# A change to a kernel

A Trainium2 kernel in Tile. Each change is traced through the code before it is run; then its result is given, and at the end why.

## The inputs

From the reference program:

~~~python
kernel_name = 'mk_gnn_resnorm_d1_gnn_r8_db2771'
_drawn_inputs = setup_inputs
def setup_inputs(seed: int=0):
    np.random.seed(seed)
    _w = jnp.asarray
    def _rec_inputs():
        import jax
        import jax.numpy as jnp
        _gk = jax.random.key(seed)
        x = -0.000202 + 1 * jax.random.normal(jax.random.fold_in(_gk, 1), (6250, 128), jnp.float32)
        _s = jax.random.randint(jax.random.fold_in(_gk, 2), (100000,), 0, 6250, jnp.int32)
        _d = jax.random.randint(jax.random.fold_in(_gk, 3), (100000,), 0, 6250, jnp.int32)
        _loop = jnp.arange(6250, dtype=jnp.int32)
        src = jnp.concatenate([_s, _d, _loop])
        dst = jnp.concatenate([_d, _s, _loop])
        _o = jnp.argsort(dst, stable=True)
        src = src[_o]
        dst = dst[_o]
        edge_attr_128 = -6.47781e-05 + 0.999943 * jax.random.normal(jax.random.fold_in(_gk, 11), (206250, 128), jnp.float32)
        return (x, src, dst, edge_attr_128)
    x, src, dst, edge_attr_128 = _rec_inputs()
    def _L0_gnn_setup():
        import jax, jax.numpy as jnp
        import numpy as np
        N_NODES = 6250
        N_EDGES = 200000
        DIM_H = 128
        N_HEADS = 8
        OUT_DIM = DIM_H // N_HEADS
        key = jax.random.key(seed)
        ks = jax.random.split(key, 7)
        scale = 1.0 / np.sqrt(DIM_H)
        return {'h': jax.random.normal(ks[0], (N_NODES, DIM_H), dtype=jnp.float32), 'edge_attr': jax.random.normal(ks[1], (N_EDGES, DIM_H), dtype=jnp.float32), 'WQ': jax.random.normal(ks[2], (DIM_H, DIM_H), dtype=jnp.float32) * scale, 'WK': jax.random.normal(ks[3], (DIM_H, DIM_H), dtype=jnp.float32) * scale, 'WV': jax.random.normal(ks[4], (DIM_H, DIM_H), dtype=jnp.float32) * scale, 'WE': jax.random.normal(ks[5], (DIM_H, DIM_H), dtype=jnp.float32) * scale, 'edge_index': jax.random.randint(ks[6], (2, N_EDGES), 0, N_NODES, dtype=jnp.int64)}
    _L0_gnn_all = _L0_gnn_setup()
    _L0_gnn_in = {k: v for k, v in _L0_gnn_all.items() if k in ('WQ', 'WK', 'WV', 'WE')}
    del _L0_gnn_all
    return {'x': x, 'src': src, 'dst': dst, 'edge_attr_128': edge_attr_128, 'L0_gnn_WQ': _L0_gnn_in['WQ'], 'L0_gnn_WK': _L0_gnn_in['WK'], 'L0_gnn_WV': _L0_gnn_in['WV'], 'L0_gnn_WE': _L0_gnn_in['WE']}
def setup_inputs(seed=0):
    import zlib
    import numpy as np
    out = dict(_drawn_inputs(seed))
    spreads = {}
    factors = {}
    for name, (base, spread) in spreads.items():
        noise = np.random.default_rng([zlib.crc32(name.encode()), seed]).standard_normal(out[name].shape)
        drawn = base * np.exp(spread * noise) if base else spread * noise
        out[name] = jnp.asarray(drawn.astype(out[name].dtype))
    for name, factor in factors.items():
        out[name] = (out[name] * factor).astype(out[name].dtype)
    return out
~~~

## The kernel

This version passes the check below. Parts that the changes do not touch are left out, as marked.

~~~python
from contextlib import ExitStack
import concourse.bass as bass
import concourse.tile as tile
from concourse import mybir
from concourse.bass import ds
from concourse._compat import with_exitstack
F32 = mybir.dt.float32
I32 = mybir.dt.int32
BF16 = mybir.dt.bfloat16
U8 = mybir.dt.uint8
AF = mybir.ActivationFunctionType
ALU = mybir.AluOpType
AX = mybir.AxisListType
P = 128
N, E, D, H, DH = 6250, 206250, 128, 8, 16
NT = (E + P - 1) // P
EPAD = NT * P
B = 4
G = 4
HW = 64
HALF = 16
DRIFT = 24
LEFT, RIGHT = 43, 128
XC = LEFT + N + RIGHT
MW = D + H
CH = 8
GB = 13
XB = 12
LOCK = XB + 6
STEP = 3
GLEAD = 2
OHB = 3
TAIL = 8
NX = 7
LAST = NT - TAIL
QL = N // P
HEAD = 132
NG = (NT + G - 1) // G
AHEAD = 2
EB = 6
SLAG = 2
WT = 8
RC = 16
NJ = (NT + WT - 1) // WT
QW = 42
QP = 3
QROWS = QP * QW
QLOOK = 3
QREG = 16
COL0 = 26
COLP = (11, 5)
COLN = 8
COLV = 6
COLL = 8
RING = 4096
SUMS = 8
XT_AT = RING + P
NB = (N + P - 1) // P
def cut_batches():
    out, t = [], 0
    while t < NT:
        k = B
        if t >= NT - TAIL:
            k = 2 if NT - t > 3 else 1
        out.append(range(t, t + k))
        t += k
    return out
def column_tiles():
    batches = cut_batches()
    at = (COL0 + k * COLP[0] // COLP[1] for k in range(len(batches)))
    return [batches[b][-1] for b in at if b < len(batches) and batches[b][-1] < NT - TAIL - 4 * B]
def pair_of(t):
    return (t // (2 * G), t // G % 2) if t < LAST else (NT, 1)
def pair_start(k):
    return (2 * k * G * N + NT // 2) // NT - DRIFT
def window_start(t):
    k, half = pair_of(t)
    return QL * P + HW if k == NT else pair_start(k) + HALF * half
def q_built(j):
    return min(NB, (j * N // NJ + 3 * P - 1) // P)
@with_exitstack
def edge_attention(ctx: ExitStack, tc: tile.TileContext, x, xT, srcT, srcC, dstT, dstB, dst0, bnd, lo, eaT,
                   wq, wkv, we, out, kv, qtab, qs, relD):
    nc = tc.nc
    cp = ctx.enter_context(tc.tile_pool(name="const", bufs=1))
    xz = cp.tile([P, XC, 2], F32, name="xz")
    xT_sb = xz[:, :, 0]
    C0 = min(NT, HEAD)
    src_sb = [cp.tile([P, C0], I32, name="src0"), cp.tile([P, max(1, NT - C0)], I32, name="src1")]
    nc.sync.dma_start(src_sb[0], srcT[:, :C0])
    wkv_sb = cp.tile([D, 2 * D], F32, name="wkv_sb")
    nc.scalar.dma_start(wkv_sb, wkv)
    wq_sb = cp.tile([D, D], F32, name="wq_sb")
    we_sb = cp.tile([D, D], F32, name="we_sb")
    nc.scalar.dma_start(we_sb, we)
    nc.scalar.dma_start(wq_sb, wq)
    dst_sb = cp.tile([P, NT], I32, name="dst_sb")
    rel = dst_sb.bitcast(F32)
    ones = cp.tile([P, 1], F32, name="ones")
    nc.vector.memset(ones, 1.0)
    iota_f = cp.tile([P, P], F32, name="iota_f")
    shift = cp.tile([P, 3 * P], F32, name="shift")
    ident = cp.tile([P, P], F32, name="ident")
    onehots = [cp.tile([P, 2, B, P], F32, name=f"onehot{i}") for i in range(OHB)]
    cnt_i = cp.tile([1, 1], I32, name="cnt_i")
    batches = cut_batches()
    nbat = len(batches)
    col_batches = [t // B for t in column_tiles()]
    col_half = (len(col_batches) + 1) // 2
    col_at = cp.tile([col_half, 2, P], I32, name="col_at")
    def src_col(t):
        return src_sb[0][:, t:t + 1] if t < C0 else src_sb[1][:, t - C0:t - C0 + 1]
    with ExitStack() as fast:
        ip = fast.enter_context(tc.tile_pool(name="init", bufs=1))
        ep = fast.enter_context(tc.tile_pool(name="edges", bufs=EB))
        cuts = [XC * i // NX for i in range(NX + 1)]
        for i, (a, b) in enumerate(zip(cuts, cuts[1:])):
            st = ep.tile([P, CH * P], F32, name="ea")
            nc.sync.dma_start(st[:, :b - a], xT[:, a:b])
            if i % 2:
                nc.vector.tensor_copy(xT_sb[:, a:b], st[:, :b - a])
            else:
                nc.scalar.copy(xT_sb[:, a:b], st[:, :b - a])
        nc.scalar.dma_start(dst_sb[:, :C0], dstT[:, :C0])
        lo_sb = ip.tile([P, NG], I32, name="lo_sb")
        nc.scalar.dma_start(lo_sb, lo)
        io_i = ip.tile([P, 3 * P], I32, name="io_i")
        nc.gpsimd.iota(io_i, pattern=[[1, 3 * P]], base=-P, channel_multiplier=-1)
        io2 = ip.tile([P, P], I32, name="io2")
        nc.gpsimd.iota(io2, pattern=[[1, P]], base=0, channel_multiplier=0)
        nc.vector.tensor_scalar(shift[:HW], io_i[:HW], 0, None, op0=ALU.is_equal)
        nc.vector.tensor_scalar(shift[HW:], io_i[HW:], HALF - HW, None, op0=ALU.is_equal)
        nc.vector.tensor_scalar(ident, io_i[:, P:2 * P], 0, None, op0=ALU.is_equal)
        for h in range(2):
            for tl in onehots:
                nc.vector.memset(tl[:, h, :, HW - HW * h:P - HW * h], 0.0)
        nc.vector.tensor_copy(iota_f, io2)
        dB_sb = [ip.tile([P, WT * P], I32, name="dB_sb", bufs=1)]
        nc.scalar.dma_start(dB_sb[0][:min(P, NJ)], dstB[:min(P, NJ)])
        bnd_c = ip.tile([P, (NJ + P - 1) // P], I32, name="bnd_c")
        nc.scalar.dma_start(bnd_c, bnd[1:].rearrange("o (g p) -> p (o g)", p=P))
        starts = ip.tile([1, NJ], I32, name="starts")
        nc.scalar.dma_start(starts, dst0)
        bnd_r = ip.tile([1, NJ], I32, name="bnd_r")
        nc.scalar.dma_start(bnd_r, bnd[:1, :NJ])
        nc.vector.tensor_tensor(starts, starts, bnd_r, op=ALU.min)
        nc.vector.tensor_scalar(starts, starts, QP, None, op0=ALU.mult)
        third = ip.tile([P, 1], I32, name="third")
        nc.gpsimd.iota(third, pattern=[[0, 1]], base=0, channel_multiplier=21846)
        nc.vector.tensor_scalar(third, third, 16, None, op0=ALU.arith_shift_right)
        node = ip.tile([P, 1], F32, name="node")
        nc.vector.tensor_copy(node, third)
        cn = ip.tile([P, 16], F32, name="cn")
        nc.vector.memset(cn, 0.0)
        counts = []
        def count(rows, cl, vals, hi):
            nc.vector.tensor_scalar(cl, vals, 0.0, float(hi), op0=ALU.max, op1=ALU.min)
            nc.vector.tensor_tensor(cl, cl, vals, op=ALU.is_equal)
            nc.vector.tensor_reduce(cn[:rows, len(counts):len(counts) + 1], cl, axis=AX.X, op=ALU.add)
            counts.append(rows)
        def from_window(i):
            a, k = i * P, min(P, NJ - i * P)
            if i == len(dB_sb):
                dB_sb.append(ip.tile([P, WT * P], I32, name="dB_sb", bufs=1))
                nc.sync.dma_start(dB_sb[i][:k], dstB[a:a + k])
            d = dB_sb[i]
            w = ip.tile([P, 1], F32, name="wq0", bufs=2)
            nc.vector.tensor_tensor(w[:k], d[:k, :1], bnd_c[:k, i:i + 1], op=ALU.min)
            r = ip.tile([P, WT * P], BF16, name="relq", bufs=1)
            nc.vector.tensor_scalar(r[:k], d[:k], w[:k], None, op0=ALU.subtract)
            nc.sync.dma_start(relD[a:a + k], r[:k])
            cl = ep.tile([P, CH * P], F32, name="ea")
            count(k, cl[:k], r[:k], QW - 1)
        def relative(a, b):
            while a < b:
                g = a // G
                if a % G or b - a < G:
                    e = min(b, (g + 1) * G)
                    nc.vector.tensor_tensor(rel[:, a:e], dst_sb[:, a:e],
                                            lo_sb[:, g:g + 1].to_broadcast([P, e - a]), op=ALU.subtract)
                else:
                    e = b - (b - a) % G
                    k = (e - a) // G
                    nc.vector.tensor_tensor(
                        rel[:, a:e].rearrange("p (g t) -> p g t", t=G),
                        dst_sb[:, a:e].rearrange("p (g t) -> p g t", t=G),
                        lo_sb[:, g:g + k, None].to_broadcast([P, k, G]), op=ALU.subtract)
                a = e
        relative(0, C0)
        def late_loads():
            if NT > C0:
                nc.sync.dma_start(src_sb[1], srcT[:, C0:])
                nc.sync.dma_start(dst_sb[:, C0:], dstT[:, C0:])
        def count_inside():
            W = 4 * 2 * D
            for a in range(0, NT, W):
                e = min(NT, a + W)
                cl = ep.tile([P, CH * P], F32, name="ea")[:, :e - a]
                count(P, cl, rel[:, a:e], HW - 1)
            nc.vector.tensor_reduce(cn[:, :1], cn, axis=AX.X, op=ALU.add)
            pc = psT.tile([1, 1], F32, name="pc", tag="oT")
            nc.tensor.matmul(pc, cn[:, :1], ones, start=True, stop=True)
            nc.vector.tensor_copy(cnt_i, pc)
        gp = fast.enter_context(tc.tile_pool(name="gather", bufs=GB))
        wp = fast.enter_context(tc.tile_pool(name="work", bufs=3))
        sp = fast.enter_context(tc.tile_pool(name="sums", bufs=7))
        psE = fast.enter_context(tc.tile_pool(name="psE", bufs=1, space=bass.MemoryType.PSUM))
        psQ = fast.enter_context(tc.tile_pool(name="psQ", bufs=1, space=bass.MemoryType.PSUM))
        psT = fast.enter_context(tc.tile_pool(name="psT", bufs=2, space=bass.MemoryType.PSUM))
        psA = fast.enter_context(tc.tile_pool(name="psA", bufs=2, space=bass.MemoryType.PSUM))
        psX = fast.enter_context(tc.tile_pool(name="psX", bufs=1, space=bass.MemoryType.PSUM))
        iota_p = psX.tile([P, HW], F32, name="iota_p")
        exp_p = psX.tile([P, B, H], F32, name="exp_p")
        nc.vector.tensor_copy(iota_p, iota_f[:, :HW])
        def pair_bank(i, name, shape):
            pool, tag = ((psE, "eps"), (psT, "oT"), (psQ, "qps"), (psT, "oT"))[i % 4]
            return pool.tile(shape, F32, name=name, tag=tag)
        KB = 4
        def table(b0):
            st = ep.tile([P, CH * P], F32, name="ea").rearrange("p (k f) -> p k f", k=KB)
            blocks = range(b0, min(NB, b0 + KB))
            for b in blocks:
                n = min(P, N - b * P)
                ps = pair_bank(b, "kvacc", [P, 2 * D])
                made = nc.tensor.matmul(ps[:n], xT_sb[:, LEFT + b * P:LEFT + b * P + n], wkv_sb,
                                        start=True, stop=True)
                if b % 2:
                    nc.vector.tensor_copy(st[:n, b - b0, :], ps[:n])
                else:
                    nc.scalar.copy(st[:n, b - b0, :], ps[:n])
            full = [b for b in blocks if (b + 1) * P <= N]
            if full:
                nc.sync.dma_start(
                    kv[b0 * P:(b0 + len(full)) * P].rearrange("(b p) f -> p b f", p=P),
                    st[:, :len(full), :])
            if len(full) < len(blocks):
                b = blocks[-1]
                nc.sync.dma_start(kv[b * P:N], st[:N - b * P, b - b0, :])
            return made
        manual = []
        xbs, stores, norms, pending, ready, finished, loaded_x = {}, [], [], [], [], [], set()
        built, qwork, loaded, regs, rels = [], [], {}, [], {}
        def q_rows(q):
            n = min(P, N - q * P)
            ps = psT.tile([P, D], F32, name="qrows", tag="oT")
            nc.tensor.matmul(ps[:n], xT_sb[:, LEFT + q * P:LEFT + q * P + n], wq_sb, start=True, stop=True)
            yield ps
            st = wp.tile([P, QP, D], BF16, name="qst", bufs=2)
            r1 = wp.tile([P, D], F32, name="qr1", bufs=2)
            yield nc.vector.tensor_copy(st[:n, 0, :], ps[:n])
            yield nc.vector.tensor_tensor(r1[:n], ps[:n], st[:n, 0, :], op=ALU.subtract)
            yield nc.vector.tensor_copy(st[:n, 1, :], r1[:n])
            yield nc.vector.tensor_tensor(st[:n, 2, :], r1[:n], st[:n, 1, :], op=ALU.subtract)
            nc.sync.dma_start(qs[q * P * QP:(q * P + n) * QP].rearrange("(p s) f -> p s f", s=QP), st[:n])
            built.append(q)
        def build_q(until, now):
            while qwork or (now and len(built) < until):
                if not qwork:
                    qwork.append(q_rows(len(built)))
                if next(qwork[0], None) is None:
                    qwork.pop()
                if not now:
                    break
        def load_q(j):
            if j >= NJ or j in loaded:
                return
            if j % QREG == 0:
                regs[:] = nc.values_load_multi_w_load_instructions(
                    starts[0:1, j:min(NJ, j + QREG)], engines=(mybir.EngineType.SP,),
                    min_val=0, max_val=(N - QW) * QP,
                    skip_runtime_bounds_check_because="starts are bounded by bnd")[1]
            loaded[j] = wp.tile([QROWS, D], BF16, name="qw", bufs=QLOOK + 2)
            nc.sync.dma_start(loaded[j], qs[ds(regs[j % QREG], QROWS), :])
        def load_rel(c):
            if c in rels or c * RC >= NT:
                return
            n = min(RC, NT - c * RC) * P
            rels[c] = wp.tile([QROWS, RC * P], BF16, name="relb", bufs=2)
            nc.sync.dma_start(rels[c][:, :n], relD.rearrange("j e -> (j e)")[None, c * RC * P:c * RC * P + n]
                              .to_broadcast([QROWS, n]))
        chunks, aggs, sums, st8, expanded = {}, {}, {}, {}, {}
        ohs, ohTs = {}, {}
        def load_chunk(c):
            if c in chunks or c * CH >= NT:
                return
            n = min(CH, NT - c * CH) * P
            tl = ep.tile([P, CH * P], F32, name="ea")
            nc.sync.dma_start(tl[:, :n], eaT[:, c * CH * P:c * CH * P + n])
            chunks[c] = tl
        def ea_tiles(t, n):
            load_chunk(t // CH)
            j = t % CH * P
            return chunks[t // CH][:, j:j + n * P]
        def lag(b):
            return max(STEP, 12 - (b - LOCK) // 16)
        col_tiles, xz_bytes = {}, xz.rearrange("p n z -> p (n z)").bitcast(U8)
        used = [0]
        copied, projected = [0, 0], []
        runs = P // COLN
        kinds = [range(runs - COLV), range(runs - COLV, runs)]
        ahead = [None, None]
        def addresses(v):
            k, j = divmod(copied[v], len(kinds[v]))
            if k >= len(col_batches):
                return None
            j = kinds[v][j] * COLN
            return nc.values_load_multi_w_load_instructions(
                col_at[k % col_half:k % col_half + 1, k // col_half, j:j + COLN],
                engines=((mybir.EngineType.Activation, mybir.EngineType.DVE)[v],),
                min_val=XT_AT + 8 * LEFT - 4, max_val=XT_AT + 8 * (LEFT + N - 1),
                skip_runtime_bounds_check_because="edges name nodes")[1]
        def columns(b, v, most=runs):
            mine = kinds[v]
            due = int((b - COL0 + COLL) * len(mine) * COLP[1] / COLP[0] + 1e-6)
            while most and copied[v] < min(due, len(col_batches) * len(mine)):
                k, j = divmod(copied[v], len(mine))
                at = ahead[v] or addresses(v)
                copied[v] += 1
                ahead[v] = addresses(v)
                most -= 1
                if k not in col_tiles:
                    col_tiles[k] = wp.tile([P, P], F32, name="xcol", bufs=5)
                to, j = col_tiles[k].bitcast(U8), mine[j] * COLN
                if v:
                    for c in range(0, COLN, 2):
                        nc.vector.tensor_tensor(to[:, 4 * (j + c):4 * (j + c) + 8], xz_bytes[:, ds(at[c] - XT_AT, 8)],
                                                xz_bytes[:, ds(at[c + 1] - XT_AT, 8)], op=ALU.bitwise_or)
                else:
                    for c in range(COLN):
                        nc.scalar.copy(to[:, 4 * (j + c):4 * (j + c) + 4], xz_bytes[:, ds(at[c] - XT_AT, 4)])
        def project_columns(b):
            if b not in col_batches:
                return
            g = gathered[b]
            k = col_batches.index(b)
            pk = psT.tile([P, 2 * D], F32, name="colkv", tag="oT")
            nc.tensor.matmul(pk, col_tiles.pop(k), wkv_sb, start=True, stop=True)
            projected.append((g, pk))
        def place_columns():
            while projected:
                g, pk = projected.pop()
                nc.scalar.copy(g[:, B - 1, :], pk)
        def gather(b, made=None):
            rows, f = (x, D) if b < XB else (kv, 2 * D)
            g = gp.tile([P, B, 2 * D], F32, name="kvrows")
            for i, t in enumerate(batches[b]):
                if b in col_batches and i == B - 1:
                    continue
                k = min(P, (E - t * P + 63) // 64 * 64)
                if k < P:
                    nc.vector.memset(g[k:, i, :], 0.0)
                ins = nc.gpsimd.indirect_dma_start(
                    out=g[:k, i, :f], out_offset=None, in_=rows,
                    in_offset=bass.IndirectOffsetOnAxis(ap=src_col(t)[:k], axis=0))
                if i == 0 and b >= LOCK:
                    made = expanded[b - lag(b)]
                if i == 0 and made is not None:
                    tc.add_manual_dep(ins.ins, made.ins.name,
                                      mybir.DependencyInfo(mybir.DependencyClass.Sync, mybir.DependencyReason.DATA),
                                      reason="gathers keep to TensorE's pace")
            return g
        def project(g, n):
            pt = psT.tile([P, B, P], F32, name="xtps", tag="oT")
            for i in range(n):
                nc.tensor.transpose(pt[:, i, :], g[:, i, :D], ident)
            xgT = wp.tile([P, B, P], F32, name="xgT", tag="kq", bufs=2)
            nc.scalar.copy(xgT[:, :n], pt[:, :n])
            for i in range(0, n, 2):
                k = min(2, n - i)
                pk = pair_bank(i // 2, "kvps", [P, 2, 2 * D])
                for j in range(k):
                    nc.tensor.matmul(pk[:, j, :], xgT[:, i + j, :], wkv_sb, start=True, stop=True)
                nc.scalar.copy(g[:, i:i + k, :], pk[:, :k, :])
        def pairs(b):
            return 2 if b % 2 == 0 and b + 1 < nbat and batches[b + 1][-1] < LAST else 1
        def stage_0(b):
# ... lines 377 to 389 left out
            else:
                nc.vector.tensor_tensor(base, iota_p[:, None, :].to_broadcast([P, n, HW]),
                                        rel[:, t0:t0 + n, None].to_broadcast([P, n, HW]), op=ALU.is_equal)
            for i in range(k):
                ohs[b + i] = oh[:, h + i]
        def stage_0t(b):
            if b in ohTs:
                return
            t0, n, k = batches[b][0], len(batches[b]), pairs(b)
            ohT = wp.tile([QROWS, 2 * B * P], BF16, name="onehotT", bufs=3)
            e0 = t0 % RC * P
            w = n * P if k == 1 else 2 * B * P
            nc.vector.tensor_scalar(ohT[:, :w], rels[t0 // RC][:, e0:e0 + w], node[:QROWS], None,
                                    op0=ALU.is_equal)
            for i in range(k):
                ohTs[b + i] = ohT[:, i * B * P:i * B * P + n * P]
        def stage_a(b, g):
            t0, n = batches[b][0], len(batches[b])
            if b < XB:
                project(g, n)
            ohT = ohTs.pop(b)
            pq = psQ.tile([P, B, D], F32, name="qps")
            for i in range(n):
                expanded[b] = nc.tensor.matmul(pq[:, i, :], ohT[:, i * P:i * P + P], loaded[t0 // WT],
                                               start=True, stop=True)
            pe = psE.tile([P, B, D], F32, name="eps")
            ea = ea_tiles(t0, n)
            for i in range(n):
                nc.tensor.matmul(pe[:, i, :], ea[:, i * P:i * P + P], we_sb, start=True, stop=True)
            st8[b] = [n, g, pq, pe]
        def stage_b(b):
            n, g, pq, pe = st8[b]
            t0 = wp.tile([P, B, D], F32, name="kq", bufs=2)
            nc.vector.tensor_tensor(t0[:, :n], g[:, :n, :D], pq[:, :n], op=ALU.mult)
            yield
            t1 = wp.tile([P, B, D], F32, name="kqe", bufs=2)
            nc.vector.tensor_tensor(t1[:, :n], t0[:, :n], pe[:, :n], op=ALU.mult)
            yield
            sc = wp.tile([P, B, H], F32, name="sc")
            nc.vector.tensor_reduce(sc[:, :n], t1[:, :n].rearrange("p b (h d) -> p b h d", h=H),
                                    axis=AX.X, op=ALU.add)
            yield
            nc.vector.tensor_scalar(sc[:, :n], sc[:, :n], -20.0, 20.0, op0=ALU.max, op1=ALU.min)
            st8[b] = [n, g, sc]
        def weigh(b):
            n, g, sc = st8[b]
            nc.scalar.activation(exp_p[:, :n], sc[:, :n], AF.Exp, scale=0.25)
            m = wp.tile([P, B, MW], F32, name="msg")
            nc.scalar.activation(m[:, :n, D:], sc[:, :n], AF.Exp, scale=0.25)
            st8[b] = [n, g, m]
        def windows(q):
            return [(k, pair_start(k) - q * P) for k in range(min(NT, LAST + 2 * G - 1) // (2 * G))
                    if -HW - HALF < pair_start(k) - q * P < P]
        def add_windows(ps, q, first, stop):
            parts = windows(q)
            for i, (k, s) in enumerate(parts):
                nc.tensor.matmul(ps, shift[:, P - s:2 * P - s], sums[k // 2][:, k % 2],
                                 start=first and i == 0, stop=stop and i == len(parts) - 1)
        fins = {}
        def finish(q):
            ps = psT.tile([P, MW], F32, name="finps", tag="oT")
            add_windows(ps, q, True, True)
            if q % 2 == 0:
                fins[q] = sp.tile([P, 2, MW], F32, name="fin", bufs=2)
            fin = fins[q - q % 2]
            nc.scalar.copy(fin[:, q % 2], ps)
            if q % 2:
                q -= 1
                pending.append(layernorm(nc, sp, fins.pop(q), xbs.pop(q), out, q, 2, stores))
        def messages(b):
            n, g, m = st8[b]
            nc.vector.tensor_tensor(
                m[:, :n, :D].rearrange("p b (h d) -> p b h d", h=H),
                g[:, :n, D:].rearrange("p b (h d) -> p b h d", h=H),
                exp_p[:, :n, :, None].to_broadcast([P, n, H, DH]), op=ALU.mult)
        def stage_c(b):
            (n, g, m), oh = st8.pop(b), ohs.pop(b)
            for i in range(n):
                t = batches[b][i]
                k, half = pair_of(t)
                q = t * N // NT // P
                if q % 2 == 0 and q < NB and q not in loaded_x:
                    loaded_x.add(q)
                    xbs[q] = load_x(nc, sp, x, q, min(2, NB - q))
                final = k == NT
                u = k if final else k // 2
                first = u not in aggs
                if first:
                    aggs[u] = psA.tile([P, 2, MW], F32, name="agg")
# ... lines 479 to 481 left out
                nc.tensor.matmul(aggs[u][:, 0 if final else k % 2], oh[:, i, :], m[:, i, :],
                                 start=not final and t % (2 * G) == 0, stop=tail)
                if tail and final:
                    norms.extend(pending)
                    pending.clear()
                    while norms:
                        fill()
                    norms.append(layernorm(nc, sp, aggs.pop(u)[:, :1], xbs.pop(QL), out, QL, 1, stores))
                elif tail and (k % 2 == 1 or t == LAST - 1):
                    sums[u] = sp.tile([P, 2, MW], F32, name="sum", bufs=SUMS)
                    nc.scalar.copy(sums[u][:, :k % 2 + 1], aggs.pop(u)[:, :k % 2 + 1])
                    while len(finished) < QL and all(v // 2 <= u for v, _ in windows(len(finished))):
                        ready.append(len(finished))
                        finished.append(u)
        gathered = {b: gather(b) for b in range(2)}
        for b0 in range(0, NB, KB):
            made = table(b0)
            if b0 < 4 * KB:
                a = XC * b0 // (4 * KB)
                nc.vector.memset(xz[:, a:XC * (b0 + KB) // (4 * KB), 1], 0.0)
            if b0 == 2 * KB:
                load_chunk(0)
            for b in range(len(gathered), min(XB, nbat)):
                if (b - 2 if b < 5 else b) * KB > b0:
                    break
                gathered[b] = gather(b, made=made)
        assert len(gathered) == min(XB, nbat)
        from_window(0)
        build_q(q_built(QLOOK + 2), True)
        nc.sync.dma_start(col_at, srcC.rearrange("(h p) e -> p h e", h=2))
        nc.vector.tensor_scalar(col_at, col_at, 8, XT_AT + 8 * LEFT, op0=ALU.mult, op1=ALU.add)
        odd = col_at[:, :, (runs - COLV) * COLN:].rearrange("k h (c z) -> k h c z", z=2)[:, :, :, 1]
        nc.vector.tensor_scalar(odd, odd, 4, None, op0=ALU.subtract)
        load_rel(0)
        for j in range(QLOOK):
            load_q(j)
        def fill():
            if qwork:
                build_q(0, False)
            elif norms and next(norms[0], None) is None:
                norms.pop(0)
        held = []
        for b in range(nbat + 3):
            if b >= XB and not manual:
                manual.append(fast.enter_context(tc.manual_schedule()))
            held += [(b + SLAG, store) for store in stores]
            stores.clear()
            if held and (held[0][0] <= b or b >= nbat):
                held.pop(0)[1]()
            if b < nbat:
                load_chunk(batches[b][0] // CH + EB - 3)
                load_rel(batches[b][0] // RC + 1)
                load_q(batches[b][0] // WT + QLOOK)
                g = gathered.pop(b)
                if b == min(XB, nbat - 1):
                    late_loads()
                if b == min(XB + 8, nbat - 1):
                    relative(C0, NT)
                if b == 14:
                    from_window(1)
                if b == 0:
                    stage_0t(0)
                stage_a(b, g)
                if b + GLEAD < nbat and b + GLEAD not in gathered:
                    gathered[b + GLEAD] = gather(b + GLEAD)
            norms.extend(pending)
            pending.clear()
            for _ in range(len(ready) if b >= nbat - 2 else 1):
                if ready:
                    finish(ready.pop(0))
            steps = stage_b(b - 1) if 0 <= b - 1 < nbat else iter(())
            next(steps, None)
            if b < nbat:
                stage_0(b)
            fill()
            next(steps, None)
            if b + 1 < nbat:
                stage_0t(b + 1)
            if b < nbat:
                columns(b, 1, 1)
            fill()
            next(steps, None)
            if b < nbat:
                columns(b, 1, 1)
            if 0 <= b - 2 < nbat:
                messages(b - 2)
            if b < nbat:
                columns(b, 1)
            fill()
            next(steps, None)
# ... lines 572 to 599 left out
def any_order(ctx, tc, x, xT_sb, srcT, dstT, eaT, wq_sb, we_sb, iota_f, out, kv, qtab):
    nc = tc.nc
    ap = ctx.enter_context(tc.tile_pool(name="any", bufs=1))
    lp = ctx.enter_context(tc.tile_pool(name="anyl", bufs=2))
    ps1 = ctx.enter_context(tc.tile_pool(name="anyps", bufs=2, space=bass.MemoryType.PSUM))
    for b in range(NB):
        n = min(P, N - b * P)
        ps = ps1.tile([P, D], F32, name="qtps")
        nc.tensor.matmul(ps[:n], xT_sb[:, LEFT + b * P:LEFT + b * P + n], wq_sb, start=True, stop=True)
        st = lp.tile([P, D], F32, name="qts")
        nc.scalar.copy(st[:n], ps[:n])
        nc.sync.dma_start(qtab[b * P:b * P + n], st[:n])
    acc = ap.tile([P, NB, MW], F32, name="acc")
    nc.vector.memset(acc, 0.0)
    with tc.For_i(0, NT, 1) as t:
        ea = lp.tile([P, P], F32, name="aea")
        nc.sync.dma_start(ea, eaT[:, ds(t * P, P)])
        si = lp.tile([P, 1], I32, name="asi")
        nc.sync.dma_start(si, srcT[:, ds(t, 1)])
        di = lp.tile([P, 1], I32, name="adi")
        nc.sync.dma_start(di, dstT[:, ds(t, 1)])
        df = lp.tile([P, 1], F32, name="adf")
        nc.vector.tensor_copy(df, di)
        qi = lp.tile([P, 1], I32, name="aqi")
        nc.vector.tensor_scalar(qi, df, 0.0, None, op0=ALU.max)
        g = lp.tile([P, 2 * D], F32, name="ag")
        nc.gpsimd.indirect_dma_start(out=g[:], out_offset=None, in_=kv,
                                     in_offset=bass.IndirectOffsetOnAxis(ap=si[:, 0:1], axis=0))
        gq = lp.tile([P, D], F32, name="agq")
        nc.gpsimd.indirect_dma_start(out=gq[:], out_offset=None, in_=qtab,
                                     in_offset=bass.IndirectOffsetOnAxis(ap=qi[:, 0:1], axis=0))
        pe = ps1.tile([P, D], F32, name="aeps")
        nc.tensor.matmul(pe, ea, we_sb, start=True, stop=True)
        nc.vector.tensor_tensor(gq, gq, g[:, :D], op=ALU.mult)
        nc.vector.tensor_tensor(gq, gq, pe, op=ALU.mult)
        sc = lp.tile([P, H], F32, name="asc")
        nc.vector.tensor_reduce(sc, gq.rearrange("p (h d) -> p h d", h=H), axis=AX.X, op=ALU.add)
        nc.vector.tensor_scalar(sc, sc, -20.0, 20.0, op0=ALU.max, op1=ALU.min)
        m = lp.tile([P, MW], F32, name="amsg")
# ... lines 639 to 642 left out
        dq = lp.tile([P, NB], F32, name="adq")
        nc.vector.tensor_scalar(dq, iota_f[:, :NB], -float(P), df, op0=ALU.mult, op1=ALU.add)
        oh = lp.tile([P, NB, P], F32, name="aoh", bufs=1)
        nc.vector.tensor_tensor(oh, iota_f[:, None, :].to_broadcast([P, NB, P]),
                                dq[:, :, None].to_broadcast([P, NB, P]), op=ALU.is_equal)
        for b0 in range(0, NB, 3):
            k = min(3, NB - b0)
            pa = ps1.tile([P, 3, MW], F32, name="aagg")
# ... lines 651 to 658 left out
def load_x(nc, sp, x, q, k):
    n = min(P, N - q * P)
    xb = sp.tile([P, k, D], F32, name="xb", bufs=2)
    nc.sync.dma_start(xb[:n], x[q * P:q * P + (k - 1) * P + n].rearrange("(b p) f -> p b f", p=n))
    return xb
def layernorm(nc, sp, agg, xb, out, q, k, stores):
    n = min(P, N - q * P)
    def new(name, *w):
        return sp.tile([P, k, *w], F32, name=name, bufs=2)
    rz, h, st, mv, v, y, vh, w = (new(*a) for a in (
        ("rz", H), ("h", D), ("st", 6), ("mv", 2), ("v", 1), ("y", 1), ("vh", 1), ("w", 1)))
# ... lines 670 to 692 left out
def kernel(x, src, dst, edge_attr_128, L0_gnn_WQ, L0_gnn_WK, L0_gnn_WV, L0_gnn_WE):
# ... lines 694 to 697 left out
    src, dst, ea = np.asarray(src), np.asarray(dst), np.asarray(edge_attr_128)
# ... lines 699 to 702 left out
    dstT = np.full(EPAD, -1, dst.dtype)
# ... lines 704 to 725 left out
    args = {k: nc.dram_tensor(k, a.shape, mybir.dt.from_np(a.dtype), kind="ExternalInput").ap()
            for k, a in arrays.items()}
    args["out"] = nc.dram_tensor("out", (N, D), F32, kind="ExternalOutput").ap()
    args["kv"] = nc.dram_tensor("kv", (N, 2 * D), F32, kind="Internal").ap()
    args["qs"] = nc.dram_tensor("qs", (N * QP, D), BF16, kind="Internal").ap()
    args["relD"] = nc.dram_tensor("relD", (NJ, WT * P), BF16, kind="Internal").ap()
    args["qtab"] = nc.dram_tensor("qtab", (N, D), F32, kind="Internal").ap()
# ... lines 733 to 737 left out
~~~

## The check

Each version is built for the chip and then run in the instruction-level simulator with its race detector on. The run must end, and the outputs must be finite and agree with the reference within bounds. A version can fail by a data race, a semaphore race, a deadlock, NaN or inf, wrong values, a read of memory that it has not written, or a refusal by the build. The simulator fills memory that was never written with NaN and refuses most reads of bytes that still belong to an earlier tile. Tile gives a tile its slot at its first write; tiles of one tag take their slots in the order in which the code first writes them, while other ready work may be reordered; a deadlock over slots is found when the kernel is built.

## Change 1, to the kernel above

~~~diff
--- before.py
+++ after.py
@@ -20,8 +20,8 @@
 HW = 64
 HALF = 16
 DRIFT = 24
-LEFT, RIGHT = 43, 128
-XC = LEFT + N + RIGHT
+LEFT = 1
+XC = LEFT + N + 1
 MW = D + H
 CH = 8
 GB = 13
@@ -37,10 +37,10 @@
 HEAD = 132
 NG = (NT + G - 1) // G
 AHEAD = 2
-EB = 6
+EB = 5
 SLAG = 2
 WT = 8
-RC = 16
+RC = 8
 NJ = (NT + WT - 1) // WT
 QW = 42
 QP = 3
@@ -48,12 +48,13 @@
 QLOOK = 3
 QREG = 16
 COL0 = 26
-COLP = (11, 5)
-COLN = 8
-COLV = 6
+COLP = (11, 6)
+COLN = 9
+COL3 = 12
+COLV = 5
 COLL = 8
 RING = 4096
-SUMS = 8
+SUMS = 4
 XT_AT = RING + P
 NB = (N + P - 1) // P
 def cut_batches():
@@ -83,7 +84,7 @@
                    wq, wkv, we, out, kv, qtab, qs, relD):
     nc = tc.nc
     cp = ctx.enter_context(tc.tile_pool(name="const", bufs=1))
-    xz = cp.tile([P, XC, 2], F32, name="xz")
+    xz = cp.tile([P, XC, 3], F32, name="xz")
     xT_sb = xz[:, :, 0]
     C0 = min(NT, HEAD)
     src_sb = [cp.tile([P, C0], I32, name="src0"), cp.tile([P, max(1, NT - C0)], I32, name="src1")]
@@ -94,8 +95,7 @@
     we_sb = cp.tile([D, D], F32, name="we_sb")
     nc.scalar.dma_start(we_sb, we)
     nc.scalar.dma_start(wq_sb, wq)
-    dst_sb = cp.tile([P, NT], I32, name="dst_sb")
-    rel = dst_sb.bitcast(F32)
+    rel = cp.tile([P, NT], BF16, name="rel")
     ones = cp.tile([P, 1], F32, name="ones")
     nc.vector.memset(ones, 1.0)
     iota_f = cp.tile([P, P], F32, name="iota_f")
@@ -121,12 +121,14 @@
                 nc.vector.tensor_copy(xT_sb[:, a:b], st[:, :b - a])
             else:
                 nc.scalar.copy(xT_sb[:, a:b], st[:, :b - a])
-        nc.scalar.dma_start(dst_sb[:, :C0], dstT[:, :C0])
         lo_sb = ip.tile([P, NG], I32, name="lo_sb")
         nc.scalar.dma_start(lo_sb, lo)
-        io_i = ip.tile([P, 3 * P], I32, name="io_i")
+        gp = fast.enter_context(tc.tile_pool(name="gather", bufs=GB))
+        io = gp.tile([P, B, 2 * D], F32, name="kvrows").rearrange("p b f -> p (b f)").bitcast(I32)
+        io_i, io2 = io[:, :3 * P], io[:, 3 * P:4 * P]
+        dst_sb, bnd_r = io[:, 4 * P:4 * P + C0], io[:1, 4 * P + C0:4 * P + C0 + NJ]
+        nc.scalar.dma_start(dst_sb, dstT[:, :C0])
         nc.gpsimd.iota(io_i, pattern=[[1, 3 * P]], base=-P, channel_multiplier=-1)
-        io2 = ip.tile([P, P], I32, name="io2")
         nc.gpsimd.iota(io2, pattern=[[1, P]], base=0, channel_multiplier=0)
         nc.vector.tensor_scalar(shift[:HW], io_i[:HW], 0, None, op0=ALU.is_equal)
         nc.vector.tensor_scalar(shift[HW:], io_i[HW:], HALF - HW, None, op0=ALU.is_equal)
@@ -141,7 +143,6 @@
         nc.scalar.dma_start(bnd_c, bnd[1:].rearrange("o (g p) -> p (o g)", p=P))
         starts = ip.tile([1, NJ], I32, name="starts")
         nc.scalar.dma_start(starts, dst0)
-        bnd_r = ip.tile([1, NJ], I32, name="bnd_r")
         nc.scalar.dma_start(bnd_r, bnd[:1, :NJ])
         nc.vector.tensor_tensor(starts, starts, bnd_r, op=ALU.min)
         nc.vector.tensor_scalar(starts, starts, QP, None, op0=ALU.mult)
@@ -166,31 +167,36 @@
             d = dB_sb[i]
             w = ip.tile([P, 1], F32, name="wq0", bufs=2)
             nc.vector.tensor_tensor(w[:k], d[:k, :1], bnd_c[:k, i:i + 1], op=ALU.min)
-            r = ip.tile([P, WT * P], BF16, name="relq", bufs=1)
+            r = ep.tile([P, CH * P], F32, name="ea").bitcast(BF16)[:, :WT * P]
             nc.vector.tensor_scalar(r[:k], d[:k], w[:k], None, op0=ALU.subtract)
             nc.sync.dma_start(relD[a:a + k], r[:k])
             cl = ep.tile([P, CH * P], F32, name="ea")
             count(k, cl[:k], r[:k], QW - 1)
-        def relative(a, b):
+        def relative(a, b, dst_sb):
+            off = a
             while a < b:
                 g = a // G
                 if a % G or b - a < G:
                     e = min(b, (g + 1) * G)
-                    nc.vector.tensor_tensor(rel[:, a:e], dst_sb[:, a:e],
+                    nc.vector.tensor_tensor(rel[:, a:e], dst_sb[:, a - off:e - off],
                                             lo_sb[:, g:g + 1].to_broadcast([P, e - a]), op=ALU.subtract)
                 else:
                     e = b - (b - a) % G
                     k = (e - a) // G
                     nc.vector.tensor_tensor(
                         rel[:, a:e].rearrange("p (g t) -> p g t", t=G),
-                        dst_sb[:, a:e].rearrange("p (g t) -> p g t", t=G),
+                        dst_sb[:, a - off:e - off].rearrange("p (g t) -> p g t", t=G),
                         lo_sb[:, g:g + k, None].to_broadcast([P, k, G]), op=ALU.subtract)
                 a = e
-        relative(0, C0)
+        relative(0, C0, dst_sb)
+        late = []
         def late_loads():
             if NT > C0:
                 nc.sync.dma_start(src_sb[1], srcT[:, C0:])
-                nc.sync.dma_start(dst_sb[:, C0:], dstT[:, C0:])
+                for a in range(C0, NT, CH * P):
+                    st, e = ep.tile([P, CH * P], F32, name="ea").bitcast(I32), min(NT, a + CH * P)
+                    nc.sync.dma_start(st[:, :e - a], dstT[:, a:e])
+                    late.append((a, e, st))
         def count_inside():
             W = 4 * 2 * D
             for a in range(0, NT, W):
@@ -201,7 +207,6 @@
             pc = psT.tile([1, 1], F32, name="pc", tag="oT")
             nc.tensor.matmul(pc, cn[:, :1], ones, start=True, stop=True)
             nc.vector.tensor_copy(cnt_i, pc)
-        gp = fast.enter_context(tc.tile_pool(name="gather", bufs=GB))
         wp = fast.enter_context(tc.tile_pool(name="work", bufs=3))
         sp = fast.enter_context(tc.tile_pool(name="sums", bufs=7))
         psE = fast.enter_context(tc.tile_pool(name="psE", bufs=1, space=bass.MemoryType.PSUM))
@@ -275,7 +280,7 @@
             if c in rels or c * RC >= NT:
                 return
             n = min(RC, NT - c * RC) * P
-            rels[c] = wp.tile([QROWS, RC * P], BF16, name="relb", bufs=2)
+            rels[c] = wp.tile([QROWS, RC * P], BF16, name="relb", bufs=3)
             nc.sync.dma_start(rels[c][:, :n], relD.rearrange("j e -> (j e)")[None, c * RC * P:c * RC * P + n]
                               .to_broadcast([QROWS, n]))
         chunks, aggs, sums, st8, expanded = {}, {}, {}, {}, {}
@@ -296,20 +301,29 @@
         col_tiles, xz_bytes = {}, xz.rearrange("p n z -> p (n z)").bitcast(U8)
         used = [0]
         copied, projected = [0, 0], []
-        runs = P // COLN
-        kinds = [range(runs - COLV), range(runs - COLV, runs)]
+        mid = P - COL3 * COLV
+        few = -(-mid // COLN)
+        cut = [mid * i // few for i in range(few + 1)] + [mid + COL3 * (i + 1) for i in range(COLV)]
+        pieces = list(zip(cut, cut[1:]))
+        kinds = [pieces[:few], pieces[few:]]
         ahead = [None, None]
         def addresses(v):
             k, j = divmod(copied[v], len(kinds[v]))
             if k >= len(col_batches):
                 return None
-            j = kinds[v][j] * COLN
+            i, j = kinds[v][j]
             return nc.values_load_multi_w_load_instructions(
-                col_at[k % col_half:k % col_half + 1, k // col_half, j:j + COLN],
+                col_at[k % col_half:k % col_half + 1, k // col_half, i:j],
                 engines=((mybir.EngineType.Activation, mybir.EngineType.DVE)[v],),
-                min_val=XT_AT + 8 * LEFT - 4, max_val=XT_AT + 8 * (LEFT + N - 1),
+                min_val=XT_AT + 12 * LEFT - 4, max_val=XT_AT + 12 * (LEFT + N - 1),
                 skip_runtime_bounds_check_because="edges name nodes")[1]
-        def columns(b, v, most=runs):
+        mixed = []
+        def part():
+            while mixed:
+                by = col_tiles[mixed.pop()].bitcast(I32)[:, mid:].rearrange("p (c z) -> p c z", z=3)
+                nc.vector.tensor_tensor(by[:, :, :2], by[:, :, :2],
+                                        by[:, :, 2:].to_broadcast([P, (P - mid) // 3, 2]), op=ALU.bitwise_xor)
+        def columns(b, v, most=P):
             mine = kinds[v]
             due = int((b - COL0 + COLL) * len(mine) * COLP[1] / COLP[0] + 1e-6)
             while most and copied[v] < min(due, len(col_batches) * len(mine)):
@@ -319,20 +333,27 @@
                 ahead[v] = addresses(v)
                 most -= 1
                 if k not in col_tiles:
-                    col_tiles[k] = wp.tile([P, P], F32, name="xcol", bufs=5)
-                to, j = col_tiles[k].bitcast(U8), mine[j] * COLN
+                    col_tiles[k] = wp.tile([P, P], F32, name="xcol", bufs=3)
+                to, (i, e) = col_tiles[k], mine[j]
                 if v:
-                    for c in range(0, COLN, 2):
-                        nc.vector.tensor_tensor(to[:, 4 * (j + c):4 * (j + c) + 8], xz_bytes[:, ds(at[c] - XT_AT, 8)],
-                                                xz_bytes[:, ds(at[c + 1] - XT_AT, 8)], op=ALU.bitwise_or)
+                    part()
+                    for c in range(0, e - i, 3):
+                        one, two, all3 = (xz_bytes[:, ds(a - XT_AT, n)].bitcast(I32)
+                                          for a, n in zip(at[c:c + 3], (12, 12, 4)))
+                        nc.vector.scalar_tensor_tensor(to.bitcast(I32)[:, i + c:i + c + 3], one, all3, two,
+                                                       op0=ALU.bitwise_xor, op1=ALU.bitwise_xor)
+                    if j + 1 == len(mine):
+                        mixed.append(k)
                 else:
-                    for c in range(COLN):
-                        nc.scalar.copy(to[:, 4 * (j + c):4 * (j + c) + 4], xz_bytes[:, ds(at[c] - XT_AT, 4)])
+                    for c in range(e - i):
+                        nc.scalar.copy(to.bitcast(U8)[:, 4 * (i + c):4 * (i + c) + 4], xz_bytes[:, ds(at[c] - XT_AT, 4)])
         def project_columns(b):
             if b not in col_batches:
                 return
             g = gathered[b]
             k = col_batches.index(b)
+            if k in mixed:
+                part()
             pk = psT.tile([P, 2 * D], F32, name="colkv", tag="oT")
             nc.tensor.matmul(pk, col_tiles.pop(k), wkv_sb, start=True, stop=True)
             projected.append((g, pk))
@@ -422,11 +443,10 @@
             t0 = wp.tile([P, B, D], F32, name="kq", bufs=2)
             nc.vector.tensor_tensor(t0[:, :n], g[:, :n, :D], pq[:, :n], op=ALU.mult)
             yield
-            t1 = wp.tile([P, B, D], F32, name="kqe", bufs=2)
-            nc.vector.tensor_tensor(t1[:, :n], t0[:, :n], pe[:, :n], op=ALU.mult)
+            nc.vector.tensor_tensor(t0[:, :n], t0[:, :n], pe[:, :n], op=ALU.mult)
             yield
             sc = wp.tile([P, B, H], F32, name="sc")
-            nc.vector.tensor_reduce(sc[:, :n], t1[:, :n].rearrange("p b (h d) -> p b h d", h=H),
+            nc.vector.tensor_reduce(sc[:, :n], t0[:, :n].rearrange("p b (h d) -> p b h d", h=H),
                                     axis=AX.X, op=ALU.add)
             yield
             nc.vector.tensor_scalar(sc[:, :n], sc[:, :n], -20.0, 20.0, op0=ALU.max, op1=ALU.min)
@@ -498,7 +518,7 @@
             made = table(b0)
             if b0 < 4 * KB:
                 a = XC * b0 // (4 * KB)
-                nc.vector.memset(xz[:, a:XC * (b0 + KB) // (4 * KB), 1], 0.0)
+                nc.vector.memset(xz[:, a:XC * (b0 + KB) // (4 * KB), 1:], 0.0)
             if b0 == 2 * KB:
                 load_chunk(0)
             for b in range(len(gathered), min(XB, nbat)):
@@ -509,10 +529,11 @@
         from_window(0)
         build_q(q_built(QLOOK + 2), True)
         nc.sync.dma_start(col_at, srcC.rearrange("(h p) e -> p h e", h=2))
-        nc.vector.tensor_scalar(col_at, col_at, 8, XT_AT + 8 * LEFT, op0=ALU.mult, op1=ALU.add)
-        odd = col_at[:, :, (runs - COLV) * COLN:].rearrange("k h (c z) -> k h c z", z=2)[:, :, :, 1]
+        nc.vector.tensor_scalar(col_at, col_at, 12, XT_AT + 12 * LEFT, op0=ALU.mult, op1=ALU.add)
+        odd = col_at[:, :, mid:].rearrange("k h (c z) -> k h c z", z=3)[:, :, :, 1]
         nc.vector.tensor_scalar(odd, odd, 4, None, op0=ALU.subtract)
         load_rel(0)
+        load_rel(1)
         for j in range(QLOOK):
             load_q(j)
         def fill():
@@ -530,13 +551,13 @@
                 held.pop(0)[1]()
             if b < nbat:
                 load_chunk(batches[b][0] // CH + EB - 3)
-                load_rel(batches[b][0] // RC + 1)
+                load_rel(batches[b][0] // RC + 2)
                 load_q(batches[b][0] // WT + QLOOK)
                 g = gathered.pop(b)
                 if b == min(XB, nbat - 1):
                     late_loads()
-                if b == min(XB + 8, nbat - 1):
-                    relative(C0, NT)
+                if late and b >= min(XB + 2, nbat - 1):
+                    relative(*late.pop(0))
                 if b == 14:
                     from_window(1)
                 if b == 0:
~~~

### Trace

1. Hunks in order.
- Constants: `LEFT = 1`, `XC = 6252`, `EB = 5`, `RC = 8`, `COLN = 9`, `COL3 = 12`, `COLV = 5`, `SUMS = 4`.
- `xz` gets three words per column; `rel` becomes a BF16 tile of its own.
- `io_i`, `io2`, `dst_sb` and `bnd_r` move into one tile of tag `kvrows`; `gp` opens earlier.
- `from_window`: `r` moves from `relq` to tag `ea`.
- `relative` takes a source and an offset; `late_loads` takes `ea` tiles for late `dstT`.
- `relb` has 3 slots and half the length.
- Column copies: DVE handles three columns with `scalar_tensor_tensor`, then `part()`; `xcol` has 3 slots.
- `stage_b` reuses `t0`; the memset covers `1:`; `col_at` is scaled by 12.
- The loop calls `load_rel(+2)` and `relative(*late.pop(0))` from b = 14.

2. Sizes: NT = 1612, NJ = 202, C0 = 132, LAST = 1604, and nbat = 406. `XT_AT` = 4224 counts a 4096-byte ring plus 128, so the limit is near 225152 bytes per partition.
The new sum is const 102720 (`xz` 75040, sources 6464, weights 2048, `rel` 3232, one-hots 12288, `ones`, `iota_f`, `shift` and `ident` 2592, `cnt_i` and `col_at` 1056). Then `ip` 6784, `ea` 20480, `kvrows` 53248, `wp` 28672, and `sp` 11200 (`fin` 2176, `sum` 4352, `xb` 2048, layernorm 2624). The total is 223104. The same sum for the old code is 223232, so space does not grow.

3. Does the three-word trick give the columns? The first operand reads `[x1, 0, 0]`. The second, 4 bytes early, reads `[0, x2, 0]`, and the scalar is x3. The result is `[x1^x3, x2^x3, x3]`, and `part()` xors the third word into the first two.
The least early read starts at byte 8, in word 2 of column 0, which the memset to 0 covers. The largest end is 75000 + 12 = 75012, below 75024. The Trainium skill's page on DVE scalar operands says that a 4-byte pointer scalar arrives as raw bits in bit-vector mode, so the values hold.
Pieces: mid = 68, few = 8, cuts 0, 8, 17, ... 68, then 80 to 128. Every DVE piece has 12 columns, a multiple of 3. `project_columns` runs `part()` if k is still in `mixed`.

4. Is BF16 enough for `rel`? Inside values are 0 to 63, exact in BF16; 64 and -1 are exact too, so outside values stay outside for `count`. The visible comparison with `iota_p` takes mixed dtypes. `stage_0`'s left-out lines are not judged.

5. Does `io` hurt the gathers? It uses words 0:384, 384:512, 512:644 and 644:846 of 1024. It is the first `kvrows` tile; gathers 0 to 11 fill the other 12 slots. Gather 12, traced at b = 10, takes the slot that `io`'s readers (those that fill `shift`, `ident` and `iota_f`, `relative(0, C0, dst_sb)` and the `starts` min) have left. All those readers come before it and wait for none of it.

6. `relb`: one chunk is now one row of `relD`. A pair's w = 1024 equals RC * P and e0 = 0 for even b. At b at most the chunks b // 2 and the next are live and b // 2 + 2 is loaded, which makes at most three. Chunks 0 and 1 are loaded before the loop. `from_window(0)` covers rows 0 to 127, and `from_window(1)` at b = 14 comes long before row 128.

7. `SUMS = 4`: pairs start 31 nodes apart and a block's windows span under 208 nodes, so at most 7 pairs, that is 4 values of u. `finish` follows one loop trip later, while the next u needs about four batches. Four slots suffice.

8. `stage_b` in place: the second multiply reads `t0` and `pe` and writes `t0` elementwise, so no other reader of the first product is lost.

9. Tag `ea` with 5 slots, in the main loop. `load_chunk(batches[b][0] // CH + EB - 3)` is chunk b // 2 + 2. At b = 0 chunk 2 is loaded; chunk 1 comes lazily at b = 2, after chunk 3. Early trips hold at most 3 or 4 chunks.
At b = 12: chunks 6, 7 and 8 are live (8 loaded on this trip). `late_loads` then runs over a = 132 and a = 1156, hence two tiles, L1 and L2. That fills all five slots.

10. At b = 14: `load_chunk(9)` takes chunk 6's slot, whose last reader is `stage_a(13)`. Live: 7, 8, 9, L1, L2. Next `relative(*late.pop(0))` reads L1, which frees it. L2 stays in `late` until b = 15.
Then `from_window(1)` runs. `r = ep.tile(... name="ea")` takes L1's slot. Live: 7, 8, 9, L2, r, again five. Then `cl = ep.tile([P, CH * P], F32, name="ea")` is first written by the clamp in `count`.

11. Can any slot come free for `cl`?
- `r`: `count` reads it as `vals` in the clamp that writes `cl`, and again in the `is_equal` after it. Its release comes after `cl`'s first write.
- L2: its only reader is the second `relative`, traced at b = 15 on DVE, behind `cl`.
- Chunk 7 holds tiles 56 to 63, for batches 14 and 15. `from_window(1)` stands before `stage_a(14)`, and its last reader is `stage_a(15)`. That needs `ohTs[15]`. For b = 14, `pairs(14)` is 2, so one `stage_0t(14)`, called at b = 13, makes both; that wait does not bind.
- Chunks 8 and 9 are read later still.

12. Could PE reach `stage_a(15)` without the stuck DVE, correcting any idea that the one-hot blocks it? `stage_a(15)` writes `eps` in `psE` with bufs = 1, and `qps` in `psQ` with bufs = 1. Batch 14's tiles must be released first, by the multiplies of `stage_b(14)` on DVE, which stand after `cl` in the code. So chunk 7's release waits for DVE work behind `cl`.

13. Could DVE work be reordered around `cl`? From b = 12 the code enters `tc.manual_schedule()`, so the written order appears to be the issue order, and VectorE is strict FIFO as the Trainium skill states. If the scheduler still moved ready work, the second `relative` could go first and free L2. The name of the context argues against that. In the old code `r` lived in `ip`, no late tiles took `ea`, and chunks 7 to 10 plus `cl` used 5 of 6 slots.

14. Forecast: the slot cycle at b = 14 is met first and does not depend on timing: `cl` waits for a slot that only later DVE work, or `cl`'s own readers, can free. The build should report a deadlock. The remaining doubt is what manual scheduling permits.

Verdict before the run: it deadlocks (chance of passing: 15 in 100).

### Result

The version deadlocked.

~~~text
DeadlockException: Deadlock detected!
Tile qps_1255 (needed by I-1256, InstMatmult from kernel.py::434) is waiting for a slot of tag 'qps' (without tag= or offset=, a tile's tag is its name) of pool 'psQ' (bufs=1); all of that tag's slots are held by qps_1194.
Tile kvrows_2465 (needed by I-2468, InstDMACopy from kernel.py::373) is waiting for a slot of tag 'kvrows' (without tag= or offset=, a tile's tag is its name) of pool 'gather' (bufs=13); all of that tag's slots are held by kvrows_1060, kvrows_1114, kvrows_1166, kvrows_1204, kvrows_1265, kvrows_1320, kvrows_1365, kvrows_1403, kvrows_1450, kvrows_1491, kvrows_1743, kvrows_1974, kvrows_2245.
Tile ea_1251 (needed by I-1252, InstTensorScalarPtr from kernel.py::158) is waiting for a slot of tag 'ea' (without tag= or offset=, a tile's tag is its name) of pool 'edges' (bufs=5); all of that tag's slots are held by ea_1029, ea_1145, ea_1154, ea_1237, ea_1248.
If the tiles on a line above must be live at the same time, raise bufs= for their tag or give some of them another tag.
  line 754, in kernel: with tile.TileContext(nc) as tc:
~~~

## Trying a fix

Steps 9 to 11 found it: ea_1251 is `cl` of `from_window(1)`, and its five holders are chunks 7, 8, 9, L2 and `r`. Batch 13's qps_1194 and the gather kvrows_2465 wait behind that. Moving `from_window(1)` past both late tiles supplies the slot without more space.

~~~diff
--- before.py
+++ after.py
@@ -559,5 +559,5 @@
                 if late and b >= min(XB + 2, nbat - 1):
                     relative(*late.pop(0))
-                if b == 14:
+                if b == 16:
                     from_window(1)
                 if b == 0:
~~~

At b = 16 both late tiles have been read, and chunk 7's last reader, `stage_a(15)`, precedes the call. Chunks 8, 9 and 10 with `r` and `cl` make exactly five. Row 128 of `relD` is first loaded at b = 252. The remaining risk was hidden by this stop: tile 3 of `xcol` starts at b = 24, so its three slots need an early projection of tile 0, likely in left-out lines. Chance of passing: 72 in 100.

The patched version passed the check.

The run confirms that five `ea` slots suffice once both late tiles are read; the patched version was not run on a chip. It cures the fault, and writes the later rows of `relD` two trips later. By the same count of slots, calling `late_loads()` after `from_window(1)` should also do; no run tried it. "Batch 13's qps_1194 and the gather kvrows_2465 wait" is wrong about qps_1194: it holds the slot, and qps_1255 waits. The run reported no fault on `xcol`; the projection's place was a guess at left-out lines.

## Why change 1 failed

The rule that decides the case is that a tile waits at its first write until a slot of its tag is free. It comes from the page's account of the check and from the message. If every release depends on work that has to come after that write, the wait never ends.

The kernel before the change was protected by `relq` in `ip` and by having no late `ea` tiles. `EB = 6` gave no margin of its own: `load_chunk` runs `EB - 3` chunks ahead, so at b = 14 the chunks hold `EB - 2` slots and leave two with either value, while L2, `r` and `cl` need three.

On a chip. The build stops while the instructions are being ordered, so no program exists and nothing reaches a chip.

The trace in hindsight. The forecast was right, and by the right cause; steps 9 to 11 decided it. The space totals of step 2 recount to 223104 and 223232.

The doubt in step 13, whether the second `relative` could be moved ahead of the clamp, is settled by the message: it was not. The waiting `qps` slot shows the block one batch earlier than step 12 put it: `stage_a(14)` already waits for `stage_b(13)`.

Step 7, four `sum` slots, is borne out for the check: the patched version keeps `SUMS = 4` and passed. Step 4 leaves part of `stage_0` unjudged because its lines are left out; the patched version ran those lines with the BF16 `rel` and passed.

To carry over. When a change moves scratch tiles into a rotating tag, list the tiles live at each trip where the new users meet the old ones, and check whether the last reader of at least one holder can run before the first write that waits. Where the look-ahead follows `bufs`, count the slots that it leaves over, not `bufs` itself.
